# A change to a kernel

A Trainium2 kernel in raw Bass. Each change is traced through the code before it is run; then its result is given, and at the end why.

## The inputs

From the reference program:

~~~python
kernel_name = 'mk_dlrm_tower_d1_rec_r8_dc2d2c'
~~~

The reference program's inputs, by name, type and shape:

~~~text
r_dense: float32 [512, 128]
ids: int32 [512, 26]
tbl_0: float32 [1250, 128]
tbl_1: float32 [125000, 128]
tbl_2: float32 [1250, 128]
tbl_3: float32 [1250, 128]
tbl_4: float32 [1000, 128]
tbl_5: float32 [1250, 128]
tbl_6: float32 [1250, 128]
tbl_7: float32 [1000, 128]
tbl_8: float32 [1000, 128]
tbl_9: float32 [1250, 128]
tbl_10: float32 [1250, 128]
tbl_11: float32 [1000, 128]
tbl_12: float32 [1000, 128]
tbl_13: float32 [12500, 128]
tbl_14: float32 [1250, 128]
tbl_15: float32 [1000, 128]
tbl_16: float32 [1250, 128]
tbl_17: float32 [1250, 128]
tbl_18: float32 [1250, 128]
tbl_19: float32 [12500, 128]
tbl_20: float32 [1000, 128]
tbl_21: float32 [1000, 128]
tbl_22: float32 [1000, 128]
tbl_23: float32 [12500, 128]
tbl_24: float32 [1250, 128]
tbl_25: float32 [1000, 128]
W_top1: float32 [479, 512]
b_top1: float32 [512]
W_top2: float32 [512, 256]
b_top2: float32 [256]
W_top3: float32 [256, 1]
~~~

## The kernel

This version passes the check below.

~~~python
from contextlib import ExitStack
import concourse.bass as bass
from concourse import mybir
VOCABS = [1250, 125000, 1250, 1250, 1000, 1250, 1250, 1000, 1000, 1250, 1250, 1000, 1000, 12500, 1250, 1000,
          1250, 1250, 1250, 12500, 1000, 1000, 1000, 12500, 1250, 1000]
P = 128
B = 512
F = len(VOCABS)
HOT = [4, 7, 8, 11]
GATHERED = [f for f in range(F) if f not in HOT]
NH, NG = len(HOT), len(GATHERED)
V = F + 1
KH = 8
HP = VOCABS[HOT[0]] // KH
HALF = 64
TILE = 2 * HALF
TILES = B // TILE
HALVES = B // HALF
SLOT_HALVES = 4
CHUNKS = HALF * NG // P
PIECES = 4
PS = HALF // PIECES
GROUP = 4
GROUPS = PS // GROUP
QUAD = 32
SLOTS = (F + 3) // 4
H1, H2 = 512, 256
N1, N2 = H1 // P, H2 // P
BANK = 512
def program(nc, table, ids, row_base, dense_t, hot_table, hot_ids, hot_rows, w1_pairs, w1_dense, b1, w2, b2, w3, y):
    f32, f32r, i32, u32 = mybir.dt.float32, mybir.dt.float32r, mybir.dt.int32, mybir.dt.uint32
    ALU = mybir.AluOpType
    ACT = mybir.ActivationFunctionType
    with ExitStack() as ctx:
        def sb(name, shape, dt=f32):
            return ctx.enter_context(nc.sbuf_tensor(name, shape, dt))
        def ps(name, shape):
            return ctx.enter_context(nc.psum_tensor(name, shape, f32))
        def sem(name):
            return ctx.enter_context(nc.semaphore(name))
        ids_sb = sb("ids_sb", [P, HALVES, CHUNKS], i32)
        base_sb = sb("base_sb", [P, CHUNKS], i32)
        rows = sb("rows", [P, SLOT_HALVES, CHUNKS], i32)
        next_rows = sb("next_rows", [P, SLOT_HALVES, CHUNKS], i32)
        gathered = sb("gathered", [P, SLOT_HALVES, CHUNKS, P])
        ident = sb("ident", [P, P])
        hot_sb = sb("hot_sb", [HP, NH, KH, P])
        hot_high = sb("hot_high", [HP, NH, KH, P], f32r)
        hot_low = sb("hot_low", [HP, NH, KH, P], f32r)
        hot_ids_sb = sb("hot_ids_sb", [HP, NH, B], i32)
        hot_rows_sb = sb("hot_rows_sb", [HP, KH])
        onehot = sb("onehot", [HP, 2, KH, B], f32r)
        extra = sb("extra", [P, NH + 1, B])
        vecs = sb("vecs", [P, 2, HALF, QUAD])
        pairs = sb("pairs", [P, SLOTS, TILE])
        w1p_sb = sb("w1p_sb", [P, SLOTS, H1])
        w1d_sb = sb("w1d_sb", [P, H1])
        b1_sb = sb("b1_sb", [P, N1])
        w2_sb = sb("w2_sb", [P, N1, H2])
        b2_sb = sb("b2_sb", [P, N2])
        w3_sb = sb("w3_sb", [P, N2])
        h1_sb = sb("h1_sb", [P, N1, TILE])
        h2_sb = sb("h2_sb", [P, N2, TILE])
        y_sb = sb("y_sb", [1, B])
        turned = ps("turned", [P, PIECES, BANK])
        dots = ps("dots", [P, 2, GROUPS, P])
        spare = ps("spare", [P, 2, BANK])
        h1_ps = [spare[:, 0, 0:TILE], spare[:, 0, TILE:2 * TILE], spare[:, 1, 0:TILE], turned[:, 3, 0:TILE]]
        h2_ps = turned[:, 0:N2, 0:TILE]
        y_ps = turned[0:1, N2, 0:TILE]
        ids_in = sem("ids_in")
        base_in = sem("base_in")
        dense_in = sem("dense_in")
        hot_in = [sem(f"hot_in{f}") for f in range(NH)]
        hot_ids_in = [sem(f"hot_ids_in{f}") for f in range(NH)]
        hot_rows_in = sem("hot_rows_in")
        w1_in = sem("w1_in")
        w2_in = sem("w2_in")
        ident_zero = sem("ident_zero")
        ident_ready = sem("ident_ready")
        half_begun = sem("half_begun")
        rows_ready = sem("rows_ready")
        next_ready = sem("next_ready")
        landed = [sem(f"landed{c}") for c in range(SLOT_HALVES * CHUNKS)]
        ids_ready = sem("ids_ready")
        high_ready = sem("high_ready")
        low_ready = sem("low_ready")
        onehot_ready = sem("onehot_ready")
        found_ready = sem("found_ready")
        found_out = sem("found_out")
        turned_ready = sem("turned_ready")
        vecs_dve = sem("vecs_dve")
        vecs_act = sem("vecs_act")
        extra_cols = sem("extra_cols")
        dots_ready = sem("dots_ready")
        pad_zero = sem("pad_zero")
        pairs_dve = sem("pairs_dve")
        pairs_act = sem("pairs_act")
        h1_low = sem("h1_low")
        h1_mid = sem("h1_mid")
        pairs_free = sem("pairs_free")
        h1_dve = sem("h1_dve")
        h1_act = sem("h1_act")
        h2_sum = sem("h2_sum")
        h2_dve = sem("h2_dve")
        h2_act = sem("h2_act")
        y_sum = sem("y_sum")
        y_ready = sem("y_ready")
        stored = sem("stored")
        def piece_parts(k):
            lo, hi = k * PS * NG, (k + 1) * PS * NG
            whole, some = [], []
            for c in range(lo // P, -(-hi // P)):
                a, b = max(lo - c * P, 0), min(hi - c * P, P)
                if (a, b) == (0, P):
                    whole.append((c, a, b, c * P - lo))
                    continue
                if a == QUAD and b > 2 * QUAD:
                    some.append((c, a, 2 * QUAD, c * P + a - lo))
                    a = 2 * QUAD
                some.append((c, a, b, c * P + a - lo))
            return whole, some
        def evacuate(copy, half, k):
            src = turned[:, k, 0:PS * NG].rearrange("p (s f) -> p s f", f=NG)
            return copy(vecs[:, half, k * PS:(k + 1) * PS, 0:NG], src)
        def spread(copy, half, k, quads):
            for j in quads:
                for q in range(4):
                    n = (F - q + 3) // 4
                    s0 = half * HALF + k * PS + j
                    cols = dots[QUAD * j:QUAD * j + F, k % 2, :, V * j + 1 + q:V * j + 1 + q + 4 * (n - 1) + 1:4]
                    dst = pairs[QUAD * q:QUAD * q + F, 0:n, s0:s0 + PS - GROUP + 1:GROUP]
                    last = copy(dst, cols.rearrange("p g t -> p t g"))
            return last
        block = ctx.enter_context(nc.Block())
        @block.sync
        def _(sp):
            sp.dma_start(ids_sb[:, :, :], ids).then_inc(ids_in, 16)
            for f in range(NH):
                sp.dma_start(hot_sb[:, f, :, :], hot_table[:, f, :, :]).then_inc(hot_in[f], 16)
            sp.dma_start(extra[:, NH, :], dense_t).then_inc(dense_in, 16)
            sp.dma_start(w1p_sb[:, :, :], w1_pairs).then_inc(w1_in, 16)
            sp.dma_start(w1d_sb[:, :], w1_dense).then_inc(w1_in, 16)
            sp.dma_start(w2_sb[:, :, :], w2).then_inc(w2_in, 16)
            sp.wait_ge(next_ready, 1)
            for h in range(SLOT_HALVES):
                sp.wait_ge(turned_ready, PIECES * (h + 1))
                sp.wait_ge(rows_ready, 16 * (h + 1))
                sp.dma_start(rows[:, h, :], next_rows[:, h, :]).then_inc(rows_ready, 16)
            sp.wait_ge(y_ready, TILES)
            sp.dma_start(y, y_sb[:, :]).then_inc(stored, 16)
            sp.wait_ge(stored, 16)
        @block.gpsimd
        def _(pool):
            nc.gpsimd.memset(ident[:, :], 0.0).then_inc(ident_zero, 1)
            pool.wait_ge(ident_zero, 1)
            nc.gpsimd.affine_select(out=ident[:, :], in_=ident[:, :], compare_op=ALU.not_equal, fill=1.0,
                                    base=0, pattern=[[-1, P]], channel_multiplier=1).then_inc(ident_ready, 1)
            nc.gpsimd.memset(vecs[:, :, :, V:QUAD], 0.0).then_inc(pad_zero, 1)
            nc.gpsimd.memset(pairs[:, :, :], 0.0).then_inc(pairs_free, 1)
            with pool.Fori(0, TILES // 2) as u:
                for h in range(SLOT_HALVES):
                    pool.wait_ge(rows_ready, 16 * (h + 1) * u + 16)
                    pool.sem_inc(half_begun, 1)
                    for c in range(CHUNKS):
                        nc.gpsimd.indirect_dma_start(
                            gathered[:, h, c, :], None, table,
                            bass.IndirectOffsetOnAxis(rows[:, h, c:c + 1].bitcast(u32), 0),
                        ).then_inc(landed[h * CHUNKS + c], 16)
        @block.tensor
        def _(pe):
            def transposes(u, v, half, k):
                def one(c, a, b, col):
                    return nc.tensor.transpose(turned[:, k, col:col + b - a], gathered[a:b, 2 * v + half, c, :],
                                               ident[a:b, a:b])
                whole, some = piece_parts(k)
                for part in some[:1] + some[-1:] + whole:
                    pe.wait_ge(landed[(2 * v + half) * CHUNKS + part[0]], 16 * u + 16)
                    if part in whole:
                        one(*part)
                for part in some:
                    last = one(*part)
                last.then_inc(turned_ready, 1)
            def dot_products(t, half, k):
                n = 8 * t + 4 * half + k
                pe.wait_ge((vecs_dve, vecs_act)[k % 2], 4 * t + 2 * half + k // 2 + 1)
                if 4 * half + k >= 2:
                    pe.wait_ge(pairs_dve, n - 1)
                    pe.wait_ge(pairs_act, n - 1)
                for g in range(GROUPS):
                    at = k * PS + g * GROUP
                    group = vecs[:, half, at:at + GROUP, :]
                    last = nc.tensor.matmul(dots[:, k % 2, g, 0:GROUP * V], group.rearrange("p s v -> p (s v)"),
                                            group[:, :, 0:V], start=True, stop=True)
                last.then_inc(dots_ready, 1)
            def one_hot_lookups():
                for f in range(NH):
                    pe.wait_ge(high_ready, f + 1)
                    pe.wait_ge(low_ready, f + 1)
                    if f >= 2:
                        pe.wait_ge(found_out, f - 1)
                    for k in range(KH):
                        pe.wait_ge(onehot_ready, KH * f + k + 1)
                        for part in (hot_high, hot_low):
                            last = nc.tensor.matmul(spare[:, f % 2, :], part[:, f, k, :], onehot[:, f % 2, k, :],
                                                    start=k == 0 and part is hot_high,
                                                    stop=k == KH - 1 and part is hot_low)
                    last.then_inc(found_ready, 1)
            def mlp(t):
                dense = vecs[:, :, :, F].rearrange("p h s -> p (h s)")
                def dense_share(i):
                    nc.tensor.matmul(h1_ps[i], w1d_sb[:, i * P:(i + 1) * P], dense, start=True, stop=False)
                for i in (0, 2, 3):
                    dense_share(i)
                pe.wait_ge(pairs_dve, 8 * t + 8)
                pe.wait_ge(pairs_act, 8 * t + 8)
                for i in range(N1):
                    if i == 1:
                        dense_share(i)
                    for s in range(SLOTS):
                        last = nc.tensor.matmul(h1_ps[i], w1p_sb[:, s, i * P:(i + 1) * P], pairs[:, s, :],
                                                start=False, stop=s == SLOTS - 1)
                    if i:
                        last.then_inc((h1_low, h1_mid, pairs_free)[i - 1], 1)
                for i in range(N1):
                    if i == 0:
                        pe.wait_ge(h1_dve, 2 * t + 1)
                    if i == 2:
                        pe.wait_ge(h1_dve, 2 * t + 2)
                    if i == 3:
                        pe.wait_ge(h1_act, t + 1)
                    for o in range(N2):
                        last = nc.tensor.matmul(h2_ps[:, o, :], w2_sb[:, i, o * P:(o + 1) * P],
                                                h1_sb[:, i, :], start=i == 0, stop=i == N1 - 1)
                        if i == N1 - 1:
                            last.then_inc(h2_sum, 1)
                pe.wait_ge(h2_dve, t + 1)
                pe.wait_ge(h2_act, t + 1)
                for o in range(N2):
                    last = nc.tensor.matmul(y_ps, w3_sb[:, o:o + 1], h2_sb[:, o, :],
                                            start=o == 0, stop=o == N2 - 1)
                last.then_inc(y_sum, 1)
                pe.wait_ge(y_ready, t + 1)
            def half_tile(t, u, v, half):
                transposes(u, v, half, 0)
                for k in range(1, PIECES):
                    late = half == 1 and k == PIECES - 1
                    if not late:
                        transposes(u, v, half, k)
                    if k == 1 and half == 0:
                        pe.wait_ge(extra_cols, t + 1)
                    dot_products(t, half, k - 1)
                    if late:
                        transposes(u, v, half, k)
                dot_products(t, half, PIECES - 1)
            one_hot_lookups()
            pe.wait_ge(ident_ready, 1)
            pe.wait_ge(pad_zero, 1)
            pe.wait_ge(found_out, NH)
            pe.wait_ge(w1_in, 32)
            pe.wait_ge(w2_in, 64)
            with pe.Fori(0, TILES // 2) as u:
                for v in range(2):
                    t = 2 * u + v
                    half_tile(t, u, v, 0)
                    half_tile(t, u, v, 1)
                    mlp(t)
        @block.vector
        def _(dve):
            copy = nc.vector.tensor_copy
            def half_tile(t, half):
                def vectors(k):
                    dve.wait_ge(turned_ready, 8 * t + 4 * half + k + 1)
                    evacuate(copy, half, k).then_inc(vecs_dve, 1)
                def products(k):
                    dve.wait_ge(dots_ready, 8 * t + 4 * half + k + 1)
                    spread(copy, half, k, (0, 1)).then_inc(pairs_dve, 1)
                vectors(0)
                if half == 0:
                    dve.wait_ge(pairs_free, t + 1)
                products(0)
                vectors(2)
                products(1)
                products(2)
                products(PIECES - 1)
            def mlp(t):
                def relu(i):
                    return nc.vector.tensor_scalar(h1_sb[:, i, :], h1_ps[i], b1_sb[:, i:i + 1], 0.0,
                                                   ALU.add, ALU.max)
                dve.wait_ge(h1_low, t + 1)
                relu(0)
                relu(1).then_inc(h1_dve, 1)
                dve.wait_ge(h1_mid, t + 1)
                relu(2).then_inc(h1_dve, 1)
                dve.wait_ge(h2_sum, N2 * t + 1)
                nc.vector.tensor_scalar(h2_sb[:, 0, :], h2_ps[:, 0, :], b2_sb[:, 0:1], 0.0,
                                        ALU.add, ALU.max).then_inc(h2_dve, 1)
                dve.wait_ge(y_sum, t + 1)
                copy(y_sb[0:1, bass.ds(t * TILE, TILE)], y_ps).then_inc(y_ready, 1)
            dve.wait_ge(ids_in, 16)
            dve.wait_ge(base_in, 16)
            base_all = base_sb[:, :].unsqueeze(1).to_broadcast([P, SLOT_HALVES, CHUNKS])
            nc.vector.tensor_tensor(rows[:, :, :], ids_sb[:, 0:SLOT_HALVES, :], base_all,
                                    ALU.add).then_inc(rows_ready, 16)
            nc.vector.tensor_tensor(next_rows[:, :, :], ids_sb[:, SLOT_HALVES:HALVES, :], base_all,
                                    ALU.add).then_inc(next_ready, 1)
            dve.wait_ge(hot_rows_in, 16)
            for f in range(NH):
                dve.wait_ge(high_ready, f + 1)
                nc.vector.tensor_tensor(hot_low[:, f, :, :], hot_sb[:, f, :, :], hot_high[:, f, :, :].bitcast(f32),
                                        ALU.subtract).then_inc(low_ready, 1)
                dve.wait_ge(ids_ready, f + 1)
                if f >= 2:
                    dve.wait_ge(found_ready, f - 1)
                for k in range(KH):
                    nc.vector.tensor_scalar(onehot[:, f % 2, k, :], turned[0:HP, f, :], hot_rows_sb[:, k:k + 1],
                                            None, ALU.is_equal).then_inc(onehot_ready, 1)
            dve.wait_ge(w2_in, 64)
            with dve.Fori(0, TILES // 2) as u:
                for v in range(2):
                    half_tile(2 * u + v, 0)
                    half_tile(2 * u + v, 1)
                    mlp(2 * u + v)
        @block.scalar
        def _(act):
            def copy(dst, src):
                return nc.scalar.activation(dst, src, ACT.Copy)
            act.dma_start(base_sb[:, :], row_base).then_inc(base_in, 16)
            for f in range(NH):
                act.dma_start(hot_ids_sb[:, f, :], hot_ids[f:f + 1, :].to_broadcast([HP, B])
                              ).then_inc(hot_ids_in[f], 16)
                if f == 0:
                    act.dma_start(hot_rows_sb[:, :], hot_rows).then_inc(hot_rows_in, 16)
            act.dma_start(b1_sb[:, :], b1).then_inc(w2_in, 16)
            act.dma_start(b2_sb[:, :], b2).then_inc(w2_in, 16)
            act.dma_start(w3_sb[:, :], w3).then_inc(w2_in, 16)
            def half_tile(t, half):
                def vectors(k):
                    act.wait_ge(turned_ready, 8 * t + 4 * half + k + 1)
                    evacuate(copy, half, k).then_inc(vecs_act, 1)
                def products(k):
                    act.wait_ge(dots_ready, 8 * t + 4 * half + k + 1)
                    spread(copy, half, k, (2, 3)).then_inc(pairs_act, 1)
                if half == 0:
                    act.wait_ge(pairs_free, t + 1)
                    copy(vecs[:, :, :, NG:V].rearrange("p h s v -> p v (h s)"),
                         extra[:, :, bass.ds(t * TILE, TILE)]).then_inc(extra_cols, 1)
                vectors(1)
                products(0)
                products(1)
                vectors(3)
                products(2)
                products(PIECES - 1)
            def mlp(t):
                act.wait_ge(pairs_free, t + 2)
                nc.scalar.activation(h1_sb[:, 3, :], h1_ps[3], ACT.Relu, bias=b1_sb[:, 3:4]).then_inc(h1_act, 1)
                act.wait_ge(h2_sum, N2 * t + 2)
                nc.scalar.activation(h2_sb[:, 1, :], h2_ps[:, 1, :], ACT.Relu,
                                     bias=b2_sb[:, 1:2]).then_inc(h2_act, 1)
            for f in range(NH):
                act.wait_ge(hot_in[f], 16)
                copy(hot_high[:, f, :, :], hot_sb[:, f, :, :]).then_inc(high_ready, 1)
                act.wait_ge(hot_ids_in[f], 16)
                copy(turned[0:HP, f, :], hot_ids_sb[:, f, :]).then_inc(ids_ready, 1)
            for f in range(NH):
                act.wait_ge(found_ready, f + 1)
                copy(extra[:, f, :], spare[:, f % 2, :]).then_inc(found_out, 1)
            act.wait_ge(found_out, NH)
            act.wait_ge(dense_in, 16)
            act.wait_ge(w2_in, 64)
            with act.Fori(0, TILES) as t:
                half_tile(t, 0)
                half_tile(t, 1)
                mlp(t)
def kernel(**inputs):
    import numpy as np
    import concourse.bacc as bacc
    from concourse.bass_utils import run_bass_kernel_spmd
    x = {name: np.asarray(a) for name, a in inputs.items()}
    def chunked(a):
        return np.ascontiguousarray(a.reshape(-1, CHUNKS, P).transpose(2, 0, 1))
    first = np.cumsum([0] + [VOCABS[f] for f in GATHERED[:-1]]).astype(np.int32)
    w1 = x["W_top1"]
    ref_number = [f + 1 for f in GATHERED + HOT] + [0]
    pair_row = {pair: r for r, pair in enumerate(zip(*np.triu_indices(V, k=1)))}
    w1_pairs = np.zeros((P, SLOTS, H1), w1.dtype)
    for m in range(1, V):
        for n in range(m):
            r = pair_row[tuple(sorted((ref_number[n], ref_number[m])))]
            w1_pairs[QUAD * ((m - 1) % 4) + n, (m - 1) // 4] = w1[r]
    n_pairs = V * F // 2
    arrays = {
        "table": np.concatenate([x[f"tbl_{f}"] for f in GATHERED]),
        "ids": chunked(x["ids"][:, GATHERED]),
        "row_base": chunked(np.tile(first, (HALF, 1)))[:, 0, :],
        "dense_t": np.ascontiguousarray(x["r_dense"].T),
        "hot_table": np.ascontiguousarray(
            np.stack([x[f"tbl_{f}"].reshape(HP, KH, P) for f in HOT], axis=1)),
        "hot_ids": np.ascontiguousarray(x["ids"][:, HOT].T),
        "hot_rows": np.arange(HP * KH, dtype=np.float32).reshape(HP, KH),
        "w1_pairs": w1_pairs,
        "w1_dense": np.ascontiguousarray(w1[n_pairs:]),
        "b1": np.ascontiguousarray(x["b_top1"].reshape(N1, P).T),
        "w2": np.ascontiguousarray(x["W_top2"].reshape(N1, P, H2).transpose(1, 0, 2)),
        "b2": np.ascontiguousarray(x["b_top2"].reshape(N2, P).T),
        "w3": np.ascontiguousarray(x["W_top3"].reshape(N2, P).T),
    }
    nc = bacc.Bacc("TRN2", target_bir_lowering=False, num_devices=1)
    aps = [nc.dram_tensor(name, a.shape, mybir.dt.from_np(a.dtype), kind="ExternalInput").ap()
           for name, a in arrays.items()]
    y = nc.dram_tensor("y", (1, B), mybir.dt.float32, kind="ExternalOutput").ap()
    program(nc, *aps, y)
    r = run_bass_kernel_spmd(nc, [arrays], core_ids=[0])
    return r.results[0]["y"].reshape(B, 1)
~~~

## The check

Each version is built for the chip and then run in the instruction-level simulator with its race detector on. The run must end, and the outputs must be finite and agree with the reference within bounds. A version can fail by a data race, a semaphore race, a deadlock, NaN or inf, wrong values, a read of memory that it has not written, or a refusal by the build. The simulator fills memory that was never written with NaN and refuses most reads of bytes that still belong to an earlier tile.

## Change 1, to the kernel above

~~~diff
--- before.py
+++ after.py
@@ -16,7 +16,6 @@
 TILE = 2 * HALF
 TILES = B // TILE
 HALVES = B // HALF
-SLOT_HALVES = 4
 CHUNKS = HALF * NG // P
 PIECES = 4
 PS = HALF // PIECES
@@ -40,9 +39,9 @@
             return ctx.enter_context(nc.semaphore(name))
         ids_sb = sb("ids_sb", [P, HALVES, CHUNKS], i32)
         base_sb = sb("base_sb", [P, CHUNKS], i32)
-        rows = sb("rows", [P, SLOT_HALVES, CHUNKS], i32)
-        next_rows = sb("next_rows", [P, SLOT_HALVES, CHUNKS], i32)
-        gathered = sb("gathered", [P, SLOT_HALVES, CHUNKS, P])
+        all_rows = sb("all_rows", [P, HALVES, CHUNKS], i32)
+        rows = sb("rows", [P, 2, CHUNKS], i32)
+        gathered = sb("gathered", [P, 2, CHUNKS, P])
         ident = sb("ident", [P, P])
         hot_sb = sb("hot_sb", [HP, NH, KH, P])
         hot_high = sb("hot_high", [HP, NH, KH, P], f32r)
@@ -65,9 +64,10 @@
         turned = ps("turned", [P, PIECES, BANK])
         dots = ps("dots", [P, 2, GROUPS, P])
         spare = ps("spare", [P, 2, BANK])
-        h1_ps = [spare[:, 0, 0:TILE], spare[:, 0, TILE:2 * TILE], spare[:, 1, 0:TILE], turned[:, 3, 0:TILE]]
-        h2_ps = turned[:, 0:N2, 0:TILE]
-        y_ps = turned[0:1, N2, 0:TILE]
+        h1_ps = [spare[:, i // 2, i % 2 * TILE:(i % 2 + 1) * TILE] for i in range(N1)]
+        h2_ps = [spare[:, o, 2 * TILE:3 * TILE] for o in range(N2)]
+        y_ps = spare[0:1, 0, 3 * TILE:4 * TILE]
+        hot_ids_ps = [dots[0:HP, i, :, :].rearrange("p g c -> p (g c)") for i in range(2)]
         ids_in = sem("ids_in")
         base_in = sem("base_in")
         dense_in = sem("dense_in")
@@ -79,9 +79,9 @@
         ident_zero = sem("ident_zero")
         ident_ready = sem("ident_ready")
         half_begun = sem("half_begun")
+        rows_found = sem("rows_found")
         rows_ready = sem("rows_ready")
-        next_ready = sem("next_ready")
-        landed = [sem(f"landed{c}") for c in range(SLOT_HALVES * CHUNKS)]
+        landed = [sem(f"landed{c}") for c in range(2 * CHUNKS)]
         ids_ready = sem("ids_ready")
         high_ready = sem("high_ready")
         low_ready = sem("low_ready")
@@ -97,7 +97,6 @@
         pairs_dve = sem("pairs_dve")
         pairs_act = sem("pairs_act")
         h1_low = sem("h1_low")
-        h1_mid = sem("h1_mid")
         pairs_free = sem("pairs_free")
         h1_dve = sem("h1_dve")
         h1_act = sem("h1_act")
@@ -105,7 +104,7 @@
         h2_dve = sem("h2_dve")
         h2_act = sem("h2_act")
         y_sum = sem("y_sum")
-        y_ready = sem("y_ready")
+        y_out = sem("y_out")
         stored = sem("stored")
         def piece_parts(k):
             lo, hi = k * PS * NG, (k + 1) * PS * NG
@@ -120,34 +119,43 @@
                     a = 2 * QUAD
                 some.append((c, a, b, c * P + a - lo))
             return whole, some
-        def evacuate(copy, half, k):
+        def evacuate(copy, m):
+            half, k = divmod(m, PIECES)
             src = turned[:, k, 0:PS * NG].rearrange("p (s f) -> p s f", f=NG)
             return copy(vecs[:, half, k * PS:(k + 1) * PS, 0:NG], src)
-        def spread(copy, half, k, quads):
+        def spread(copy, m, quads):
             for j in quads:
                 for q in range(4):
                     n = (F - q + 3) // 4
-                    s0 = half * HALF + k * PS + j
-                    cols = dots[QUAD * j:QUAD * j + F, k % 2, :, V * j + 1 + q:V * j + 1 + q + 4 * (n - 1) + 1:4]
+                    s0 = m * PS + j
+                    cols = dots[QUAD * j:QUAD * j + F, m % 2, :, V * j + 1 + q:V * j + 1 + q + 4 * (n - 1) + 1:4]
                     dst = pairs[QUAD * q:QUAD * q + F, 0:n, s0:s0 + PS - GROUP + 1:GROUP]
                     last = copy(dst, cols.rearrange("p g t -> p t g"))
             return last
         block = ctx.enter_context(nc.Block())
         @block.sync
         def _(sp):
+            def hot_ids_load(f):
+                sp.dma_start(hot_ids_sb[:, f, :], hot_ids[f:f + 1, :].to_broadcast([HP, B])
+                             ).then_inc(hot_ids_in[f], 16)
             sp.dma_start(ids_sb[:, :, :], ids).then_inc(ids_in, 16)
             for f in range(NH):
                 sp.dma_start(hot_sb[:, f, :, :], hot_table[:, f, :, :]).then_inc(hot_in[f], 16)
+                if f + 1 < NH:
+                    hot_ids_load(f + 1)
             sp.dma_start(extra[:, NH, :], dense_t).then_inc(dense_in, 16)
             sp.dma_start(w1p_sb[:, :, :], w1_pairs).then_inc(w1_in, 16)
             sp.dma_start(w1d_sb[:, :], w1_dense).then_inc(w1_in, 16)
             sp.dma_start(w2_sb[:, :, :], w2).then_inc(w2_in, 16)
-            sp.wait_ge(next_ready, 1)
-            for h in range(SLOT_HALVES):
-                sp.wait_ge(turned_ready, PIECES * (h + 1))
-                sp.wait_ge(rows_ready, 16 * (h + 1))
-                sp.dma_start(rows[:, h, :], next_rows[:, h, :]).then_inc(rows_ready, 16)
-            sp.wait_ge(y_ready, TILES)
+            sp.dma_start(b1_sb[:, :], b1).then_inc(w2_in, 16)
+            sp.dma_start(b2_sb[:, :], b2).then_inc(w2_in, 16)
+            sp.dma_start(w3_sb[:, :], w3).then_inc(w2_in, 16)
+            sp.wait_ge(rows_found, 1)
+            for h in range(2, HALVES):
+                sp.wait_ge(turned_ready, 4 * h - 4)
+                sp.wait_ge(rows_ready, 16 * (h - 1))
+                sp.dma_start(rows[:, h % 2, :], all_rows[:, h, :]).then_inc(rows_ready, 16)
+            sp.wait_ge(y_out, TILES + 1)
             sp.dma_start(y, y_sb[:, :]).then_inc(stored, 16)
             sp.wait_ge(stored, 16)
         @block.gpsimd
@@ -158,154 +166,143 @@
                                     base=0, pattern=[[-1, P]], channel_multiplier=1).then_inc(ident_ready, 1)
             nc.gpsimd.memset(vecs[:, :, :, V:QUAD], 0.0).then_inc(pad_zero, 1)
             nc.gpsimd.memset(pairs[:, :, :], 0.0).then_inc(pairs_free, 1)
-            with pool.Fori(0, TILES // 2) as u:
-                for h in range(SLOT_HALVES):
-                    pool.wait_ge(rows_ready, 16 * (h + 1) * u + 16)
+            def gather(half):
+                for c in range(CHUNKS):
+                    nc.gpsimd.indirect_dma_start(
+                        gathered[:, half, c, :], None, table,
+                        bass.IndirectOffsetOnAxis(rows[:, half, c:c + 1].bitcast(u32), 0),
+                    ).then_inc(landed[half * CHUNKS + c], 16)
+            pool.wait_ge(rows_ready, 16)
+            gather(0)
+            gather(1)
+            with pool.Fori(1, TILES) as t:
+                for half in range(2):
+                    pool.wait_ge(rows_ready, 32 * t + 16 * half)
                     pool.sem_inc(half_begun, 1)
-                    for c in range(CHUNKS):
-                        nc.gpsimd.indirect_dma_start(
-                            gathered[:, h, c, :], None, table,
-                            bass.IndirectOffsetOnAxis(rows[:, h, c:c + 1].bitcast(u32), 0),
-                        ).then_inc(landed[h * CHUNKS + c], 16)
+                    gather(half)
         @block.tensor
         def _(pe):
-            def transposes(u, v, half, k):
+            def look_up(f):
+                pe.wait_ge(high_ready, f + 1)
+                pe.wait_ge(low_ready, f + 1)
+                if f >= 2:
+                    pe.wait_ge(found_out, f - 1)
+                for k in range(KH):
+                    pe.wait_ge(onehot_ready, KH * f + k + 1)
+                    for part in (hot_high, hot_low):
+                        last = nc.tensor.matmul(spare[:, f % 2, :], part[:, f, k, :], onehot[:, f % 2, k, :],
+                                                start=k == 0 and part is hot_high,
+                                                stop=k == KH - 1 and part is hot_low)
+                last.then_inc(found_ready, 1)
+            def transposes(t, m):
+                half, k = divmod(m, PIECES)
                 def one(c, a, b, col):
-                    return nc.tensor.transpose(turned[:, k, col:col + b - a], gathered[a:b, 2 * v + half, c, :],
+                    return nc.tensor.transpose(turned[:, k, col:col + b - a], gathered[a:b, half, c, :],
                                                ident[a:b, a:b])
                 whole, some = piece_parts(k)
                 for part in some[:1] + some[-1:] + whole:
-                    pe.wait_ge(landed[(2 * v + half) * CHUNKS + part[0]], 16 * u + 16)
+                    pe.wait_ge(landed[half * CHUNKS + part[0]], 16 * t + 16)
                     if part in whole:
                         one(*part)
                 for part in some:
                     last = one(*part)
                 last.then_inc(turned_ready, 1)
-            def dot_products(t, half, k):
-                n = 8 * t + 4 * half + k
-                pe.wait_ge((vecs_dve, vecs_act)[k % 2], 4 * t + 2 * half + k // 2 + 1)
-                if 4 * half + k >= 2:
-                    pe.wait_ge(pairs_dve, n - 1)
-                    pe.wait_ge(pairs_act, n - 1)
+            def dot_products(t, m):
+                pe.wait_ge((vecs_dve, vecs_act)[m % 2], 4 * t + m // 2 + 1)
+                if m >= 2:
+                    pe.wait_ge(pairs_dve, 8 * t + m - 1)
+                    pe.wait_ge(pairs_act, 8 * t + m - 1)
+                half, k = divmod(m, PIECES)
                 for g in range(GROUPS):
                     at = k * PS + g * GROUP
                     group = vecs[:, half, at:at + GROUP, :]
-                    last = nc.tensor.matmul(dots[:, k % 2, g, 0:GROUP * V], group.rearrange("p s v -> p (s v)"),
+                    last = nc.tensor.matmul(dots[:, m % 2, g, 0:GROUP * V], group.rearrange("p s v -> p (s v)"),
                                             group[:, :, 0:V], start=True, stop=True)
                 last.then_inc(dots_ready, 1)
-            def one_hot_lookups():
-                for f in range(NH):
-                    pe.wait_ge(high_ready, f + 1)
-                    pe.wait_ge(low_ready, f + 1)
-                    if f >= 2:
-                        pe.wait_ge(found_out, f - 1)
-                    for k in range(KH):
-                        pe.wait_ge(onehot_ready, KH * f + k + 1)
-                        for part in (hot_high, hot_low):
-                            last = nc.tensor.matmul(spare[:, f % 2, :], part[:, f, k, :], onehot[:, f % 2, k, :],
-                                                    start=k == 0 and part is hot_high,
-                                                    stop=k == KH - 1 and part is hot_low)
-                    last.then_inc(found_ready, 1)
-            def mlp(t):
-                dense = vecs[:, :, :, F].rearrange("p h s -> p (h s)")
+            def mlp(t, between=lambda m: None):
+                dense = extra[:, NH, bass.ds(t * TILE, TILE)]
                 def dense_share(i):
                     nc.tensor.matmul(h1_ps[i], w1d_sb[:, i * P:(i + 1) * P], dense, start=True, stop=False)
-                for i in (0, 2, 3):
-                    dense_share(i)
+                pe.wait_ge(y_out, t + 1)
+                dense_share(0)
+                dense_share(2)
                 pe.wait_ge(pairs_dve, 8 * t + 8)
                 pe.wait_ge(pairs_act, 8 * t + 8)
                 for i in range(N1):
-                    if i == 1:
+                    if i % 2:
                         dense_share(i)
                     for s in range(SLOTS):
                         last = nc.tensor.matmul(h1_ps[i], w1p_sb[:, s, i * P:(i + 1) * P], pairs[:, s, :],
                                                 start=False, stop=s == SLOTS - 1)
-                    if i:
-                        last.then_inc((h1_low, h1_mid, pairs_free)[i - 1], 1)
-                for i in range(N1):
-                    if i == 0:
-                        pe.wait_ge(h1_dve, 2 * t + 1)
-                    if i == 2:
-                        pe.wait_ge(h1_dve, 2 * t + 2)
-                    if i == 3:
-                        pe.wait_ge(h1_act, t + 1)
-                    for o in range(N2):
-                        last = nc.tensor.matmul(h2_ps[:, o, :], w2_sb[:, i, o * P:(o + 1) * P],
+                    if i % 2:
+                        last.then_inc((h1_low, pairs_free)[i // 2], 1)
+                between(2)
+                pe.wait_ge(h1_dve, t + 1)
+                pe.wait_ge(h1_act, t + 1)
+                for o in range(N2):
+                    for i in range(N1):
+                        last = nc.tensor.matmul(h2_ps[o], w2_sb[:, i, o * P:(o + 1) * P],
                                                 h1_sb[:, i, :], start=i == 0, stop=i == N1 - 1)
-                        if i == N1 - 1:
-                            last.then_inc(h2_sum, 1)
+                    last.then_inc(h2_sum, 1)
+                between(3)
                 pe.wait_ge(h2_dve, t + 1)
                 pe.wait_ge(h2_act, t + 1)
                 for o in range(N2):
                     last = nc.tensor.matmul(y_ps, w3_sb[:, o:o + 1], h2_sb[:, o, :],
                                             start=o == 0, stop=o == N2 - 1)
                 last.then_inc(y_sum, 1)
-                pe.wait_ge(y_ready, t + 1)
-            def half_tile(t, u, v, half):
-                transposes(u, v, half, 0)
-                for k in range(1, PIECES):
-                    late = half == 1 and k == PIECES - 1
-                    if not late:
-                        transposes(u, v, half, k)
-                    if k == 1 and half == 0:
-                        pe.wait_ge(extra_cols, t + 1)
-                    dot_products(t, half, k - 1)
-                    if late:
-                        transposes(u, v, half, k)
-                dot_products(t, half, PIECES - 1)
-            one_hot_lookups()
             pe.wait_ge(ident_ready, 1)
+            look_up(0)
+            look_up(1)
+            for m in range(PIECES):
+                transposes(0, m)
+            look_up(2)
+            look_up(3)
             pe.wait_ge(pad_zero, 1)
             pe.wait_ge(found_out, NH)
             pe.wait_ge(w1_in, 32)
             pe.wait_ge(w2_in, 64)
-            with pe.Fori(0, TILES // 2) as u:
-                for v in range(2):
-                    t = 2 * u + v
-                    half_tile(t, u, v, 0)
-                    half_tile(t, u, v, 1)
-                    mlp(t)
+            with pe.Fori(0, TILES - 1) as t:
+                pe.wait_ge(extra_cols, t + 1)
+                for m in range(2 * PIECES):
+                    if 4 <= m + 2 < 8:
+                        transposes(t, m + 2)
+                    if m + 2 >= 8:
+                        transposes(t + 1, m + 2 - 8)
+                    dot_products(t, m)
+                mlp(t, lambda m: transposes(t + 1, m))
+            t = TILES - 1
+            pe.wait_ge(extra_cols, t + 1)
+            for m in range(2 * PIECES):
+                if 4 <= m + 2 < 7:
+                    transposes(t, m + 2)
+                if m == 6:
+                    transposes(t, 7)
+                dot_products(t, m)
+            mlp(t)
         @block.vector
         def _(dve):
             copy = nc.vector.tensor_copy
-            def half_tile(t, half):
-                def vectors(k):
-                    dve.wait_ge(turned_ready, 8 * t + 4 * half + k + 1)
-                    evacuate(copy, half, k).then_inc(vecs_dve, 1)
-                def products(k):
-                    dve.wait_ge(dots_ready, 8 * t + 4 * half + k + 1)
-                    spread(copy, half, k, (0, 1)).then_inc(pairs_dve, 1)
-                vectors(0)
-                if half == 0:
-                    dve.wait_ge(pairs_free, t + 1)
-                products(0)
-                vectors(2)
-                products(1)
-                products(2)
-                products(PIECES - 1)
-            def mlp(t):
-                def relu(i):
-                    return nc.vector.tensor_scalar(h1_sb[:, i, :], h1_ps[i], b1_sb[:, i:i + 1], 0.0,
+            def vectors(t, m):
+                dve.wait_ge(turned_ready, 8 * t + m + 1)
+                evacuate(copy, m).then_inc(vecs_dve, 1)
+            def products(t, m):
+                dve.wait_ge(dots_ready, 8 * t + m + 1)
+                spread(copy, m, (0, 1)).then_inc(pairs_dve, 1)
+            def mlp(t, last_tile=False):
+                dve.wait_ge(h1_low, t + 1)
+                for i in (0, 1):
+                    last = nc.vector.tensor_scalar(h1_sb[:, i, :], h1_ps[i], b1_sb[:, i:i + 1], 0.0,
                                                    ALU.add, ALU.max)
-                dve.wait_ge(h1_low, t + 1)
-                relu(0)
-                relu(1).then_inc(h1_dve, 1)
-                dve.wait_ge(h1_mid, t + 1)
-                relu(2).then_inc(h1_dve, 1)
+                last.then_inc(h1_dve, 1)
+                if not last_tile:
+                    vectors(t + 1, 2)
                 dve.wait_ge(h2_sum, N2 * t + 1)
-                nc.vector.tensor_scalar(h2_sb[:, 0, :], h2_ps[:, 0, :], b2_sb[:, 0:1], 0.0,
+                nc.vector.tensor_scalar(h2_sb[:, 0, :], h2_ps[0], b2_sb[:, 0:1], 0.0,
                                         ALU.add, ALU.max).then_inc(h2_dve, 1)
                 dve.wait_ge(y_sum, t + 1)
-                copy(y_sb[0:1, bass.ds(t * TILE, TILE)], y_ps).then_inc(y_ready, 1)
-            dve.wait_ge(ids_in, 16)
-            dve.wait_ge(base_in, 16)
-            base_all = base_sb[:, :].unsqueeze(1).to_broadcast([P, SLOT_HALVES, CHUNKS])
-            nc.vector.tensor_tensor(rows[:, :, :], ids_sb[:, 0:SLOT_HALVES, :], base_all,
-                                    ALU.add).then_inc(rows_ready, 16)
-            nc.vector.tensor_tensor(next_rows[:, :, :], ids_sb[:, SLOT_HALVES:HALVES, :], base_all,
-                                    ALU.add).then_inc(next_ready, 1)
-            dve.wait_ge(hot_rows_in, 16)
-            for f in range(NH):
+                copy(y_sb[0:1, bass.ds(t * TILE, TILE)], y_ps).then_inc(y_out, 1)
+            def look_up(f):
                 dve.wait_ge(high_ready, f + 1)
                 nc.vector.tensor_tensor(hot_low[:, f, :, :], hot_sb[:, f, :, :], hot_high[:, f, :, :].bitcast(f32),
                                         ALU.subtract).then_inc(low_ready, 1)
@@ -313,65 +310,119 @@
                 if f >= 2:
                     dve.wait_ge(found_ready, f - 1)
                 for k in range(KH):
-                    nc.vector.tensor_scalar(onehot[:, f % 2, k, :], turned[0:HP, f, :], hot_rows_sb[:, k:k + 1],
+                    nc.vector.tensor_scalar(onehot[:, f % 2, k, :], hot_ids_ps[f % 2], hot_rows_sb[:, k:k + 1],
                                             None, ALU.is_equal).then_inc(onehot_ready, 1)
+            nc.vector.memset(y_sb[:, :], 0.0).then_inc(y_out, 1)
+            dve.wait_ge(ids_in, 16)
+            dve.wait_ge(base_in, 16)
+            base_all = base_sb[:, :].unsqueeze(1).to_broadcast([P, HALVES, CHUNKS])
+            nc.vector.tensor_tensor(rows[:, :, :], ids_sb[:, 0:2, :], base_all[:, 0:2, :],
+                                    ALU.add).then_inc(rows_ready, 16)
+            nc.vector.tensor_tensor(all_rows[:, :, :], ids_sb[:, :, :], base_all, ALU.add).then_inc(rows_found, 1)
+            dve.wait_ge(hot_rows_in, 16)
+            look_up(0)
+            look_up(1)
+            look_up(2)
+            vectors(0, 0)
+            vectors(0, 2)
+            look_up(3)
             dve.wait_ge(w2_in, 64)
-            with dve.Fori(0, TILES // 2) as u:
-                for v in range(2):
-                    half_tile(2 * u + v, 0)
-                    half_tile(2 * u + v, 1)
-                    mlp(2 * u + v)
+            with dve.Fori(0, TILES - 1) as t:
+                dve.wait_ge(pairs_free, t + 1)
+                products(t, 0)
+                products(t, 1)
+                vectors(t, 4)
+                products(t, 2)
+                products(t, 3)
+                vectors(t, 6)
+                products(t, 4)
+                products(t, 5)
+                vectors(t + 1, 0)
+                products(t, 6)
+                products(t, 7)
+                mlp(t)
+            t = TILES - 1
+            dve.wait_ge(pairs_free, t + 1)
+            for m in range(2 * PIECES):
+                products(t, m)
+                if m in (1, 3):
+                    vectors(t, m + 3)
+            mlp(t, last_tile=True)
         @block.scalar
         def _(act):
             def copy(dst, src):
                 return nc.scalar.activation(dst, src, ACT.Copy)
-            act.dma_start(base_sb[:, :], row_base).then_inc(base_in, 16)
-            for f in range(NH):
-                act.dma_start(hot_ids_sb[:, f, :], hot_ids[f:f + 1, :].to_broadcast([HP, B])
-                              ).then_inc(hot_ids_in[f], 16)
-                if f == 0:
-                    act.dma_start(hot_rows_sb[:, :], hot_rows).then_inc(hot_rows_in, 16)
-            act.dma_start(b1_sb[:, :], b1).then_inc(w2_in, 16)
-            act.dma_start(b2_sb[:, :], b2).then_inc(w2_in, 16)
-            act.dma_start(w3_sb[:, :], w3).then_inc(w2_in, 16)
-            def half_tile(t, half):
-                def vectors(k):
-                    act.wait_ge(turned_ready, 8 * t + 4 * half + k + 1)
-                    evacuate(copy, half, k).then_inc(vecs_act, 1)
-                def products(k):
-                    act.wait_ge(dots_ready, 8 * t + 4 * half + k + 1)
-                    spread(copy, half, k, (2, 3)).then_inc(pairs_act, 1)
-                if half == 0:
-                    act.wait_ge(pairs_free, t + 1)
-                    copy(vecs[:, :, :, NG:V].rearrange("p h s v -> p v (h s)"),
-                         extra[:, :, bass.ds(t * TILE, TILE)]).then_inc(extra_cols, 1)
-                vectors(1)
-                products(0)
-                products(1)
-                vectors(3)
-                products(2)
-                products(PIECES - 1)
-            def mlp(t):
+            def vectors(t, m):
+                act.wait_ge(turned_ready, 8 * t + m + 1)
+                evacuate(copy, m).then_inc(vecs_act, 1)
+            def products(t, m):
+                act.wait_ge(dots_ready, 8 * t + m + 1)
+                spread(copy, m, (2, 3)).then_inc(pairs_act, 1)
+            def not_gathered(t):
+                copy(vecs[:, :, :, NG:V].rearrange("p h s v -> p v (h s)"),
+                     extra[:, :, bass.ds(t * TILE, TILE)]).then_inc(extra_cols, 1)
+            def mlp(t, last_tile=False):
                 act.wait_ge(pairs_free, t + 2)
-                nc.scalar.activation(h1_sb[:, 3, :], h1_ps[3], ACT.Relu, bias=b1_sb[:, 3:4]).then_inc(h1_act, 1)
+                for i in (2, 3):
+                    last = nc.scalar.activation(h1_sb[:, i, :], h1_ps[i], ACT.Relu, bias=b1_sb[:, i:i + 1])
+                last.then_inc(h1_act, 1)
                 act.wait_ge(h2_sum, N2 * t + 2)
-                nc.scalar.activation(h2_sb[:, 1, :], h2_ps[:, 1, :], ACT.Relu,
-                                     bias=b2_sb[:, 1:2]).then_inc(h2_act, 1)
-            for f in range(NH):
+                nc.scalar.activation(h2_sb[:, 1, :], h2_ps[1], ACT.Relu, bias=b2_sb[:, 1:2]).then_inc(h2_act, 1)
+                if not last_tile:
+                    vectors(t + 1, 3)
+            def split_table(f):
                 act.wait_ge(hot_in[f], 16)
                 copy(hot_high[:, f, :, :], hot_sb[:, f, :, :]).then_inc(high_ready, 1)
+            def place_ids(f):
                 act.wait_ge(hot_ids_in[f], 16)
-                copy(turned[0:HP, f, :], hot_ids_sb[:, f, :]).then_inc(ids_ready, 1)
-            for f in range(NH):
+                if f >= 2:
+                    act.wait_ge(onehot_ready, KH * (f - 1))
+                copy(hot_ids_ps[f % 2], hot_ids_sb[:, f, :]).then_inc(ids_ready, 1)
+            def keep_found(f):
                 act.wait_ge(found_ready, f + 1)
                 copy(extra[:, f, :], spare[:, f % 2, :]).then_inc(found_out, 1)
+            act.dma_start(base_sb[:, :], row_base).then_inc(base_in, 16)
+            act.dma_start(hot_ids_sb[:, 0, :], hot_ids[0:1, :].to_broadcast([HP, B])).then_inc(hot_ids_in[0], 16)
+            act.dma_start(hot_rows_sb[:, :], hot_rows).then_inc(hot_rows_in, 16)
+            place_ids(0)
+            split_table(0)
+            place_ids(1)
+            split_table(1)
+            split_table(2)
+            split_table(3)
+            keep_found(0)
+            place_ids(2)
+            keep_found(1)
+            place_ids(3)
+            vectors(0, 1)
+            vectors(0, 3)
+            keep_found(2)
+            keep_found(3)
             act.wait_ge(found_out, NH)
             act.wait_ge(dense_in, 16)
+            not_gathered(0)
+            act.wait_ge(pairs_free, 1)
             act.wait_ge(w2_in, 64)
-            with act.Fori(0, TILES) as t:
-                half_tile(t, 0)
-                half_tile(t, 1)
+            with act.Fori(0, TILES - 1) as t:
+                products(t, 0)
+                products(t, 1)
+                products(t, 2)
+                vectors(t, 5)
+                products(t, 3)
+                products(t, 4)
+                vectors(t, 7)
+                products(t, 5)
+                products(t, 6)
+                vectors(t + 1, 1)
+                products(t, 7)
+                not_gathered(t + 1)
                 mlp(t)
+            t = TILES - 1
+            for m in range(2 * PIECES):
+                products(t, m)
+                if m in (2, 5):
+                    vectors(t, m + 3 if m == 2 else 7)
+            mlp(t, last_tile=True)
 def kernel(**inputs):
     import numpy as np
     import concourse.bacc as bacc
~~~

### Trace

1. The hunks in order.
   - Constants: `SLOT_HALVES` goes.
   - Buffers: `all_rows` [P,8,11] is added, and `rows` and `gathered` shrink to two halves.
   - PSUM: `h1_ps`, `h2_ps` and `y_ps` all move into `spare`. The hot ids move from `turned` into `dots`, as `hot_ids_ps`.
   - Semaphores: `rows_found` and `y_out` arrive; `next_ready`, `h1_mid` and `y_ready` go; `landed` has 22 entries.
   - sync: three hot-id loads and b1, b2, w3 move here, and the row refill covers halves 2..7.
   - gpsimd: both first halves are gathered before `Fori(1, TILES)`.
   - PE, DVE, ACT: software pipeline with transposes two pieces ahead, lookups interleaved, and the last tile peeled.

2. Leftover names. `next_ready`, `h1_mid` and `y_ready` have no remaining wait. `half_begun` is still never waited on. `w2_in` gets w2, b1, b2 and w3, so 64, and `w1_in` gets 32. `hot_ids_in[0]` is raised by ACT, 1..3 by `hot_ids_load(f + 1)` for f=0..2.

3. Row refill. DVE raises `rows_ready` to 16. For h=2, sync waits `turned_ready` 4 and `rows_ready` 16, and its copy makes 32. h=3 waits 8 and 32, making 48. h=7 waits 24 and 96, making 112. gpsimd waits 32 and 48 at t=1, 64 and 80 at t=2, 96 and 112 at t=3. Each refill waits for the previous total, so only one is in flight on the semaphore.
   Can a refill overwrite indices that a gather still reads? Four pieces of a half wait for chunks 0,1,2 / 2,3,4,5 / 5,6,7,8 / 8,9,10, so `turned_ready` 4 implies that all 11 gathers landed and were read. The same chain orders the next gather's write into `gathered[:, half]` and its `landed` increments. `all_rows` is covered by `rows_found`.

4. Prologue, for a deadlock.
   - ACT: place 0, split 0, place 1, splits 1..3, keep 0 (`found_ready` 1), place 2 (`onehot_ready` 8), keep 1, place 3 (16), vectors 1 and 3, keep 2, keep 3.
   - DVE: look-ups 0, 1, 2, vectors 0 and 2, look-up 3.
   - PE: look-ups 0, 1, four transposes, look-ups 2, 3.
   
   DVE look-up 2 needs `ids_ready` 3, which needs keep 0 and so PE look-up 0. DVE vectors 0 needs transposes, which follow PE look-up 1 and the independent gathers. PE look-up 3 needs `low_ready` 4, which comes after DVE vectors 2, whose transposes are already issued. No cycle.

5. Prologue banks. `dots[:, i]` is 4*128 fp32, one bank. Place 2 writes bank 0 after `onehot_ready` 8, when DVE has finished f=0 and may read only bank 1. Place 3 writes bank 1 after 16, with DVE on bank 0. The first dot product writes `dots` after PE has seen `onehot_ready` 32. The `onehot` slot is reused after `found_ready` f-1, and the `spare` slot after `found_out` f-1.

6. `turned` reuse. Transpose m+2 is issued before dot product m. Bank (m+2)%4 needs piece m-2 evacuated, and `dot_products(t, m-2)` already waited for it. At m=6 tile t+1's piece 0 follows the wait for piece 4; at m=7 piece 1 follows 5; `between(2)` follows 6 and `between(3)` follows 7. In the last tile, piece 7 at m=6 needs piece 3, waited at dot 3.

7. Counts of `vecs_dve` and `vecs_act`. Even pieces run on DVE in order 0,2 (prologue), 4,6, then next 0, and 2 in `mlp`. Odd pieces run on ACT as 1,3,5,7, next 1, next 3. The wait 4t+m//2+1 matches each.
   Is `vecs` overwritten early? DVE writes next piece 0 after `dots_ready` 8t+6, and ACT writes next piece 1 after 8t+7. `not_gathered(t + 1)` follows `products(t, 7)`, thus 8t+8. The dense columns are no longer read by the MLP, so no later reader is left behind.

8. Steady-state deadlock, t=1. DVE `vectors(t, 4)` before products 2: transpose 4 precedes dot 2. ACT `vectors(t, 5)` before products 3: transpose 5 precedes dot 3. Dot 5 waits for pairs 8t+4, products up to 3, which ACT runs after vectors 5. Dot 6 needs products up to 4; dot 7 needs products up to 5, and ACT reaches those after vectors 7, whose transpose precedes dot 5. Next piece 0 precedes dot 6 and next piece 1 precedes dot 7. In the last tile, ACT runs vectors 7 after products 5, and transpose 7 comes before dot 6.

9. MLP accumulation in two banks. The Trainium skill's PSUM page says a matmul with the first flag clears the written bits of the whole bank on the 32-partition quadrants that it writes. Bank 0: share 0 starts, group 0 ends, then share 1 starts. Bank 1: share 2 starts, group 2 ends, then share 3 starts. h2 output 0 opens bank 0 and closes before y opens it; output 1 uses bank 1. No two groups are open in one bank.

10. MLP bank collisions, which that page reports as errors per bank and quadrant. DVE reads bank 0 after `h1_low` while PE writes bank 1. ACT reads bank 1 after `pairs_free` while PE writes `turned` bank 2. h2 starts after `h1_dve` and `h1_act`; DVE reads bank 0 during PE's output 1 in bank 1. y starts after `h2_dve` and `h2_act`. The next `dense_share(0)` waits `y_out` t+1: 1 from the memset, 2 after tile 0's copy, 4 at t=3. sync waits 5. DVE and ACT share a `dots` bank only in different quadrants, partitions 0..58 against 64..122.

11. `y_sb` memset against the y copies on DVE: are they ordered without relying on the queue? The copy waits `y_sum`, which PE raises after waiting `y_out` 1. That chain closes it.

12. New dense operand: `extra[:, NH, bass.ds(t * TILE, TILE)]` on PE, fp32 in SBUF. Its DMA is awaited by ACT through `dense_in` before `not_gathered(0)`, and PE waits `extra_cols`. Offsets run 0..384, in bounds. A register offset on a matmul's moving operand is new here; the Trainium skill does not say it is barred. Slicing `base_all[:, 0:2, :]` gives the matching [P,2,11].

13. `pairs` reuse. DVE waits `pairs_free` t+1. ACT waits 1 before the loop and t+2 in each `mlp`. First writes to `dots` in a tile follow the previous `mlp`'s wait for 8t+8. `h1_sb` and `h2_sb` are rewritten only after later PE signals that follow their readers. PSUM stays at 4+2+2 banks and SBUF shrinks.

14. No fault was met. The riskiest new access is the MLP's shared use of `spare`, closed by `pe.wait_ge(y_out, t + 1)` together with the h1 and h2 waits. What remains is a builder objection to the register-offset operand, which no printed line suggests. The forecast is a pass.

Verdict before the run: it passes the check (chance of passing: 88 in 100).

### Result

The version passed the check.

## Why change 1 passed

A near version failed with a data race:

~~~text
RaceCondition: Single-core race (core 0)
WRITE(pairs) without proper synchronization with prior op WRITE(pairs) which is Pool instruction #9, but this WRITE is only synchronized with Pool instructions through #8.
Prior Instruction I-122 :  PL Memset out=[dt.float32@pairs_set:[[896, 128], [1, 896]]] mode=Const constant=0  update:S[pairs_free]++1
Current Instruction I-1086 : ACT Activation wait:S[dots_ready]>=R[Activation_tmp_1083] out=[dt.float32@pairs_set+2:[[896, 26], [128, 7], [4, 4]]] in=[dt.float32@dots_set+65591:[[1024, 26], [4, 7], [128, 4]], 0, 1, 0] func=ActivationFunctionType.Copy 
  Fil
~~~

From that version to this one:

~~~diff
--- before.py
+++ after.py
@@ -152,11 +152,8 @@
             sp.dma_start(w3_sb[:, :], w3).then_inc(w2_in, 16)
             sp.wait_ge(rows_found, 1)
-            with sp.Fori(0, TILES - 1) as t:
-                for half in range(2):
-                    sp.wait_ge(turned_ready, 8 * t + 4 * half + 4)
-                    sp.wait_ge(rows_ready, 32 * t + 16 * half + 16)
-                    sp.dma_start(rows[:, half, :],
-                                 all_rows[:, bass.ds(2 * t + 2 + half, 1), :].rearrange("p a c -> p (a c)")
-                                 ).then_inc(rows_ready, 16)
+            for h in range(2, HALVES):
+                sp.wait_ge(turned_ready, 4 * h - 4)
+                sp.wait_ge(rows_ready, 16 * (h - 1))
+                sp.dma_start(rows[:, h % 2, :], all_rows[:, h, :]).then_inc(rows_ready, 16)
             sp.wait_ge(y_out, TILES + 1)
             sp.dma_start(y, y_sb[:, :]).then_inc(stored, 16)
@@ -405,4 +402,5 @@
             act.wait_ge(dense_in, 16)
             not_gathered(0)
+            act.wait_ge(pairs_free, 1)
             act.wait_ge(w2_in, 64)
             with act.Fori(0, TILES - 1) as t:
~~~

The easiest break was the ScalarE's first store into `pairs`, because the change drops its old per-tile `act.wait_ge(pairs_free, t + 1)`. In the passing kernel that wait stood in `half_tile` before `products(0)`. The new version keeps the order with one `act.wait_ge(pairs_free, 1)` before the loop. The `pairs` memset itself raises that semaphore.

Without that line, `products(t, 0)` waits only for `dots_ready`. PE reaches the first dot product after `pe.wait_ge(pad_zero, 1)`, which the memset of `vecs` raises, one instruction before the memset of `pairs`. The message says so: the write is synchronized only through Pool instruction #8, while the memset I-122 is #9. I-1086 writes `pairs_set+2` and reads `dots_set+65591`, which is 64*1024 + 55: the copy with j = 2, q = 0, m = 0.

VectorE is safe through its own `dve.wait_ge(pairs_free, t + 1)`. ScalarE's later tiles follow `act.wait_ge(pairs_free, t + 2)` in the previous `mlp`. The gathers issued after the memset give no substitute. The rule that decides is the message's; the order comes from the code. Whether a chip would lose data is not run.

The trace in hindsight. The forecast was right. Step 13 decided it with "ACT waits 1 before the loop", but did not name the memset this orders; step 14 ranked `spare` as riskiest instead.

Step 1, "`h1_ps`, `h2_ps` and `y_ps` all move into `spare`", is false for `h1_ps`: entries 0 to 2 already stood there at the same columns, and only entry 3 moved, out of `turned`.

Step 10, "partitions 0..58 against 64..122", is off by one: with F = 26 the last partitions read are 57 and 121.

The pass settles step 12's doubt about the build accepting a register offset on the matmul's moving operand. Step 14's "which no printed line suggests" holds, and the build raised no such objection.

To carry over. When a per-tile wait is moved or dropped in a software-pipelined rewrite, check that each engine's first write to bytes that a Pool memset writes still follows that memset, since a semaphore raised by an earlier Pool instruction does not cover it.
